# A change to a kernel

A Trainium2 kernel in Tile for eight cores. Each change is traced through the code before it is run; then its result is given, and at the end why.

## The inputs

From the reference program:

~~~python
kernel_name = 'mk_early_fusion_d1_tok_img1024_r4_9fe0ab'
~~~

The reference program's inputs, by name, type and shape, before any split over the cores:

~~~text
x: bfloat16 [64, 3, 224, 224]
txt: bfloat16 [64, 32, 256]
L0_tok_W_embed: bfloat16 [768, 256]
L0_tok_b_embed: bfloat16 [256]
L0_tok_pos_embed: bfloat16 [1, 196, 256]
L0_attn_Wq: bfloat16 [256, 256]
L0_attn_Wk: bfloat16 [256, 256]
L0_attn_Wv: bfloat16 [256, 256]
L0_attn_Wo: bfloat16 [256, 256]
L0_attn_bo: bfloat16 [256]
L0_ffn_w_up: bfloat16 [1024, 256]
L0_ffn_w_down: bfloat16 [256, 1024]
~~~

## The kernel

This version passes the check below.

~~~python
import concourse.bass as bass
import concourse.tile as tile
from concourse import mybir
from concourse.masks import make_identity
F32 = mybir.dt.float32
BF16 = mybir.dt.bfloat16
ACT = mybir.ActivationFunctionType
ALU = mybir.AluOpType
AX = mybir.AxisListType
ET = mybir.EngineType
NB = 8
S = 228
NI = 196
T0, T1 = 128, 100
TSZ = (T0, T1)
D = 256
H = 16
FF = 1024
LN_EPS = 1e-5
RMS_EPS = 1e-8
SHIFT = -46.0
RL_MIN, RL_MAX = 1e-33, 1e33
ALL8 = ("core_a", "core_b", "hbm")
def input_shard_spec():
    return {
        "x": (ALL8, None, None, None),
        "txt": (ALL8, None, None),
    }
ORDER = (
    "w0 a0 a0 a0 w1 w2 w3 a1 a0 a0 a1 b0 b0 u0 a1 a1 "
    "a1 b0 b1 b0 b0 v0 s0 u0 b1 u0 a2 b1 a2 v0 u0 s0 "
    "a2 a2 v0 b1 a3 v0 a3 s0 a2 s0 b0 d0 a4 b2 u0 a4 "
    "s1 b2 a3 a3 a3 b1 b1 d0 s1 b2 a5 b2 s1 s1 b3 b2 "
    "a5 b3 a4 b2 s2 e0 a4 a6 b3 a4 b3 s2 d1 a5 e0 a7 "
    "s2 a5 u0 b4 s2 d1 a6 v0 s3 d2 b4 a5 u0 b3 e0 b3 "
    "a6 s3 b4 b4 d2 e1 s3 b4 a7 s3 a6 e2 v0 b5 e0 s4 "
    "e1 c0 b4 b5 a7 e1 v0 s4 d3 b5 a6 b5 v0 e0 s4 d3 "
    "s4 v0 e1 b6 b5 s5 e0 b5 b6 d4 u0 e3 b6 s5 b6 e2 "
    "d4 e1 s5 u0 b6 d5 e2 s5 e3 s6 e4 e1 d5 a7 e2 a7 "
    "f0 f0 e3 e3 e5 e4 f1 f1 h0 e2 h0 b6 s6 e4 e3 b7 "
    "h1 e2 h1 s6 e3 d6 b7 f2 f2 h0 e5 e5 b7 f3 f3 s6 "
    "e4 b7 e5 h1 h2 e4 h2 s7 d6 e4 b7 h3 e6 h2 e5 s7 "
    "h3 s7 e6 s7 d7 e6 b7 e5 h3 e6 f4 f4 d7 e6 f5 f5 "
    "h4 e7 h4 e6 e7 e7 h4 h5 e7 f6 f6 h5 e7 e7 h5 h6 "
    "h6 f7 h6 f7 h7 h7 h7 "
)
def kernel(tc, ins, outs):
    nc = tc.nc
    x, txt = ins["x"], ins["txt"]
    out = outs[0]
    with (
        tc.sbuf_pool(name="const", bufs=1) as cp,
        tc.sbuf_pool(name="keep", bufs=1) as kp,
        tc.sbuf_pool(name="work", bufs=2) as wp,
        tc.psum_pool(name="ps_s", bufs=2) as ps_s,
        tc.psum_pool(name="ps_m", bufs=3) as ps_m,
        tc.psum_pool(name="ps_v", bufs=1) as ps_v,
    ):
        xs4 = [kp.tile([128, 8 * 2 * D], BF16, name=f"xt{i}") for i in range(4)]
        xv = [t[:, 0:14 * 224].rearrange("p (i w) -> p i w", i=14) for t in xs4]
        xs = [xv[b % 4] for b in range(NB)]
        we = cp.tile([128, 8, D], BF16, name="we")
        nc.vector.memset(we[96:128], 0.0)
        nc.vector.memset(xv[0][96:128], 0.0)
        nc.vector.memset(xv[1][96:128], 0.0)
        def x_part(eng, b, c, sh):
            src = x[b, c].rearrange("(i p) w -> p i w", p=16)
            if sh == 0:
                eng.dma_start(out=xs[b][c * 16:(c + 1) * 16, :, :], in_=src)
            else:
                eng.dma_start(out=xs[b][48 + c * 16:48 + (c + 1) * 16, :, 0:216], in_=src[:, :, 8:224])
        def load_x(b):
            for c in range(3):
                for sh in range(2):
                    x_part(nc.sync, b, c, sh)
        h = kp.tile([128, NB, 2, D], BF16, name="h")
        nc.vector.memset(h[64:128, :, 1, :], 0.0)
        nc.vector.memset(xv[2][96:128], 0.0)
        nc.vector.memset(xv[3][96:128], 0.0)
        wsrc = ins["L0_tok_W_embed"].rearrange("(cp s o) e -> s cp o e", s=2, o=8)
        nc.scalar.dma_start(out=we[0:48], in_=wsrc[0])
        x_part(nc.sync, 0, 0, 0)
        x_part(nc.gpsimd, 0, 0, 1)
        nc.scalar.dma_start(out=we[48:96], in_=wsrc[1])
        x_part(nc.sync, 0, 1, 0)
        x_part(nc.gpsimd, 0, 1, 1)
        x_part(nc.scalar, 0, 2, 1)
        x_part(nc.sync, 0, 2, 0)
        wraw = [cp.tile([128, 2, D], BF16, name="raw" + nm) for nm in "qkvo"]
        def load_w(eng, i):
            nm = ("L0_attn_Wq", "L0_attn_Wk", "L0_attn_Wv", "L0_attn_Wo")[i]
            eng.dma_start(out=wraw[i][:], in_=ins[nm].rearrange("(t p) d -> p t d", p=128))
        posb = cp.tile([128, 2, D], BF16, name="posb")
        pos = ins["L0_tok_pos_embed"]
        bb = cp.tile([128, D], BF16, name="bb")
        bo = cp.tile([128, D], BF16, name="bo")
        nc.sync.dma_start(out=posb[:, 0, :], in_=pos[0, 0:128, :])
        nc.sync.dma_start(out=posb[0:68, 1, :], in_=pos[0, 128:196, :])
        nc.sync.dma_start(out=bb[:], in_=ins["L0_tok_b_embed"][:].unsqueeze(0).to_broadcast([128, D]))
        nc.sync.dma_start(out=h[68:100, :, 1, :], in_=txt.rearrange("b t d -> t b d"))
        load_w(nc.scalar, 0)
        load_w(nc.scalar, 1)
        load_x(1)
        load_w(nc.scalar, 2)
        wu_raw = wp.tile([128, 8, D], BF16, name="wu_raw", tag="hg", bufs=3)
        nc.sync.dma_start(out=wu_raw[:], in_=ins["L0_ffn_w_up"].rearrange("(t p) d -> p t d", p=128))
        wd_raw = wp.tile([128, 2, FF], BF16, name="wd_raw", tag="wd", bufs=1)
        nc.sync.dma_start(out=wd_raw[:], in_=ins["L0_ffn_w_down"].rearrange("(t p) d -> p t d", p=128))
        load_x(2)
        load_w(nc.scalar, 3)
        nc.scalar.dma_start(out=bo[:], in_=ins["L0_attn_bo"][:].unsqueeze(0).to_broadcast([128, D]))
        load_x(3)
        ident = cp.tile([128, 128], BF16, name="ident")
        make_identity(nc, ident[:])
        ones_f = cp.tile([128, 128], F32, name="ones_f")
        nc.vector.memset(ones_f[:], 1.0)
        ones_b = cp.tile([128, 1], BF16, name="ones_b")
        nc.vector.memset(ones_b[:], 1.0)
        me = cp.tile([128, 2], F32, name="me")
        for par in range(2):
            nc.vector.tensor_reduce(out=me[:, par:par + 1], in_=ident[:].rearrange("p (a b c) -> p a b c", b=2, c=16)[:, :, par, :], axis=AX.XY, op=ALU.add)
        nhalf = cp.tile([128, 4], F32, name="nhalf")
        nc.vector.memset(nhalf[:], -0.5)
        phalf = cp.tile([128, 4], F32, name="phalf")
        nc.vector.memset(phalf[:], 0.5)
        vaug, p0s, p1s, hqs = [], [], [], []
        for i in range(2):
            v = kp.tile([128, 2, H, 32], BF16, name=f"vaug{i}")
            nc.gpsimd.memset(v[:, :, :, 16:32], 1.0)
            vaug.append(v)
            p = kp.tile([128, 2, 4, 2, 256], BF16, name=f"p0_{i}")
            nc.gpsimd.memset(p[:].rearrange("p c a r q -> p (c a r) q")[:, :, S:256], 1.0)
            p0s.append(p)
            p = kp.tile([128, 4, 4, 128], BF16, name=f"p1_{i}")
            nc.gpsimd.memset(p[:].rearrange("p a e q -> p (a e) q")[:, :, T1:128], 1.0)
            p1s.append(p)
            p = kp.tile([128, 8, 256], BF16, name=f"hq{i}")
            nc.gpsimd.memset(p[:, :, S:256], 1.0)
            hqs.append(p)
        rl = kp.tile([128, NB, 2, H], F32, name="rl")
        nc.vector.tensor_tensor(out=posb[:, 0, :], in0=posb[:, 0, :], in1=bb[:], op=ALU.add)
        nc.vector.tensor_tensor(out=posb[0:68, 1, :], in0=posb[0:68, 1, :], in1=bb[0:68, :], op=ALU.add)
        nc.scalar.preload_act_table_set("exp_and_others")
        wT = [cp.tile([128, 2, D], BF16, name=f"wT{i}") for i in range(4)]
        wqT, wkT, wvT, woT = wT
        wuT = cp.tile([128, 2, FF], BF16, name="wuT")
        wdT = cp.tile([128, 8, D], BF16, name="wdT")
        def attn_weight(i):
            pt = ps_m.tile([128, 2, D], BF16, name="mm")
            for dc in range(2):
                for oc in range(2):
                    nc.tensor.transpose(pt[:, dc, oc * 128:(oc + 1) * 128], wraw[i][:, oc, dc * 128:(dc + 1) * 128], ident[:])
            nc.scalar.copy(out=wT[i][:], in_=pt[:])
        def ternary(raw, nm, tag, bufs):
            yield
            red = cp.tile([128, 1], F32, name=nm + "red")
            junk = wp.tile(list(raw.shape), BF16, name=nm + "abs", tag=tag, bufs=bufs)
            nc.scalar.activation(out=junk[:], in_=raw[:], func=ACT.Abs, accum_out=red[:])
            yield
            ps = ps_m.tile([128, 1], F32, name="mm")
            nc.tensor.matmul(ps[:], ones_f[:], red[:], start=True, stop=True)
            thr = cp.tile([128, 2], F32, name=nm + "thr")
            k = 0.5 / (D * FF)
            nc.vector.tensor_scalar(out=thr[:, 0:1], in0=ps[:], scalar1=k, scalar2=None, op0=ALU.mult)
            nc.vector.tensor_scalar(out=thr[:, 1:2], in0=ps[:], scalar1=-k, scalar2=None, op0=ALU.mult)
            yield
            a = wp.tile(list(raw.shape), BF16, name=nm + "a", tag=tag, bufs=bufs)
            nc.vector.tensor_scalar(out=a[:], in0=raw[:], scalar1=thr[:, 0:1], scalar2=None, op0=ALU.is_gt)
            yield
            nc.vector.tensor_scalar(out=raw[:], in0=raw[:], scalar1=thr[:, 1:2], scalar2=None, op0=ALU.is_lt)
            yield
            nc.vector.tensor_tensor(out=a[:], in0=a[:], in1=raw[:], op=ALU.subtract)
            yield a
        def up_weights():
            for wu in ternary(wu_raw, "wu", "hg", 3):
                if not hasattr(wu, "shape"):
                    yield wu
            for dc in range(2):
                for q in range(2):
                    yield
                    pt = ps_m.tile([128, 512], BF16, name="mm")
                    for f in range(4):
                        nc.tensor.transpose(pt[:, f * 128:(f + 1) * 128], wu[:, q * 4 + f, dc * 128:(dc + 1) * 128], ident[:])
                    nc.scalar.copy(out=wuT[:, dc, q * 512:(q + 1) * 512], in_=pt[:])
        def down_weights():
            for wd in ternary(wd_raw, "wd", "wda", 1):
                if not hasattr(wd, "shape"):
                    yield wd
            for f in range(0, 8, 2):
                yield
                pt = ps_m.tile([128, 2, D], BF16, name="mm")
                for j in range(2):
                    for ec in range(2):
                        nc.tensor.transpose(pt[:, j, ec * 128:(ec + 1) * 128], wd[:, ec, (f + j) * 128:(f + j + 1) * 128], ident[:])
                nc.scalar.copy(out=wdT[:, f:f + 2, :], in_=pt[:])
        def stats(src, mv):
            for t in range(2):
                bs = wp.tile([128, 6], F32, name="bs", bufs=4)
                nc.vector.bn_stats(out=bs[:], in_=src[:, t, :])
                nc.vector.bn_aggr(out=mv[:, t, :], in_=bs[:])
        def normalize(src, mv, sc, xn):
            for t in range(2):
                nc.vector.tensor_scalar(out=xn[:, t, :], in0=src[:, t, :], scalar1=mv[:, t, 0:1], scalar2=sc[:, t:t + 1], op0=ALU.subtract, op1=ALU.mult)
        def transpose_tok(xn, dst, width):
            pt = ps_m.tile([128, 2, 256], BF16, name="mm")
            for t in range(2):
                for dc in range(2):
                    nc.tensor.transpose(pt[:, dc, t * 128:(t + 1) * 128], xn[:, t, dc * 128:(dc + 1) * 128], ident[:])
            nc.vector.tensor_copy(out=dst, in_=pt[:, :, 0:width])
        st1 = {}
        def stage_a(b, preload=True):
            yield
            hT = wp.tile([128, 2, NI], BF16, name="hT")
            for ec in range(2):
                ps = ps_m.tile([128, NI], F32, name="mm")
                for o in range(8):
                    rhs = xs[b].rearrange("p i (j o) -> p i j o", o=16)[:, :, :, o]
                    nc.tensor.matmul(ps[:].rearrange("p (i j) -> p i j", i=14), we[:, o, ec * 128:(ec + 1) * 128], rhs, start=(o == 0), stop=(o == 7))
                nc.scalar.copy(out=hT[:, ec, :], in_=ps[:])
                if preload and ec == 1 and b + 4 < NB:
                    load_x(b + 4)
                yield
            pt = ps_m.tile([128, 2, D], BF16, name="mm")
            for tt, n in ((0, 128), (1, 68)):
                for ec in range(2):
                    nc.tensor.transpose(pt[:n, tt, ec * 128:(ec + 1) * 128], hT[:, ec, tt * 128:tt * 128 + n], ident[:])
            for tt, n in ((0, 128), (1, 68)):
                nc.vector.tensor_tensor(out=h[:n, b, tt, :], in0=pt[:n, tt, :], in1=posb[:n, tt, :], op=ALU.add)
            yield
            mv = wp.tile([128, 2, 2], F32, name="mv", bufs=3)
            stats(h[:, b], mv)
            yield
            ve = wp.tile([128, 2], F32, name="ve", bufs=3)
            sc = wp.tile([128, 2], F32, name="sc", bufs=3)
            nc.gpsimd.tensor_scalar(out=ve[:], in0=mv[:, :, 1], scalar1=1.0, scalar2=LN_EPS, op0=ALU.mult, op1=ALU.add)
            nc.gpsimd.tensor_tensor(out=sc[:], in0=ve[:], in1=nhalf[:, 0:2], op=ALU.pow)
            st1[b] = (mv, sc)
        qkv = {}
        def stage_b(b):
            yield
            mv, sc = st1[b]
            xn = wp.tile([128, 2, D], BF16, name="xn", bufs=3)
            normalize(h[:, b], mv, sc, xn)
            yield
            xT = wp.tile([128, 2, 256], BF16, name="xT")
            transpose_tok(xn, xT[:], 256)
            yield
            qe = wp.tile([128, 2, S], BF16, name="qe")
            qo = wp.tile([128, 2, S], BF16, name="qo")
            kT = wp.tile([128, 2, 256], BF16, name="kT")
            va = vaug[b % 2]
            qkv[b] = (qe, qo, kT, va)
            pq = ps_m.tile([128, 2, S], F32, name="mm")
            for oc in range(2):
                for dc in range(2):
                    nc.tensor.matmul(pq[:, oc, :], wqT[:, dc, oc * 128:(oc + 1) * 128], xT[:, dc, 0:S], start=(dc == 0), stop=(dc == 1))
            nc.vector.tensor_scalar(out=qe[:], in0=pq[:], scalar1=me[:, 0:1], scalar2=None, op0=ALU.mult)
            nc.vector.tensor_scalar(out=qo[:], in0=pq[:], scalar1=me[:, 1:2], scalar2=None, op0=ALU.mult)
            yield
            pk = ps_m.tile([128, 2, 256], F32, name="mm")
            for oc in range(2):
                for dc in range(2):
                    nc.tensor.matmul(pk[:, oc, :], wkT[:, dc, oc * 128:(oc + 1) * 128], xT[:, dc, :], start=(dc == 0), stop=(dc == 1))
            nc.scalar.copy(out=kT[:], in_=pk[:])
            yield
            pv = ps_m.tile([128, 2, D], F32, name="mm")
            for tt in range(2):
                for dc in range(2):
                    nc.tensor.matmul(pv[:, tt, :], xT[:, dc, tt * 128:(tt + 1) * 128], wvT[:, dc, :], start=(dc == 0), stop=(dc == 1))
            nc.vector.tensor_copy(out=va[:, :, :, 0:16], in_=pv[:].rearrange("p t (h d) -> p t h d", d=16))
            yield
            nc.gpsimd.tensor_tensor(out=h[:, b], in0=h[:, b], in1=bo[:].unsqueeze(1).to_broadcast([128, 2, D]), op=ALU.add)
        def stage_s(b):
            yield
            qe, qo, kT, va = qkv[b]
            p0, p1 = p0s[b % 2], p1s[b % 2]
            for c in range(2):
                if c == 1:
                    yield
                sts = [ps_s.tile([128, 2, 512], F32, name="s") for _ in range(2)]
                for par, qq in ((0, qe), (1, qo)):
                    for a in range(4):
                        nc.tensor.matmul(sts[a // 2][:, a % 2, par * S:(par + 1) * S], kT[32 * a:32 * a + 32, c, 0:128], qq[32 * a:32 * a + 32, c, :], start=True, stop=True)
                for ap_ in range(2):
                    nc.scalar.activation(out=p0[:, c, ap_ * 2:ap_ * 2 + 2, :, 0:S], in_=sts[ap_][:, :, 0:2 * S].rearrange("p j (r q) -> p j r q", q=S), func=ACT.Exp, scale=0.25, bias=SHIFT)
                    dst = p0[:, c, ap_ * 2:ap_ * 2 + 2, :, 0:128].rearrange("p a r q -> p (a r) q")
                    nc.gpsimd.affine_select(out=dst, in_=dst, pattern=[[0, 4], [1, 128]], compare_op=ALU.is_ge, fill=0.0, base=0, channel_multiplier=-1)
            yield
            sts = [ps_s.tile([128, 2, 512], F32, name="s") for _ in range(2)]
            for c in range(2):
                for par, qq in ((0, qe), (1, qo)):
                    for a in range(4):
                        o = (c * 2 + par) * T1
                        nc.tensor.matmul(sts[a // 2][:, a % 2, o:o + T1], kT[32 * a:32 * a + 32, c, 128:256], qq[32 * a:32 * a + 32, c, 128:S], start=True, stop=True)
            for ap_ in range(2):
                nc.scalar.activation(out=p1[:, ap_ * 2:ap_ * 2 + 2, :, 0:T1], in_=sts[ap_][:, :, 0:4 * T1].rearrange("p j (e q) -> p j e q", q=T1), func=ACT.Exp, scale=0.25, bias=SHIFT)
            yield
            for ap_ in range(2):
                dst = p1[:, ap_ * 2:ap_ * 2 + 2, :, 0:T1].rearrange("p a e q -> p (a e) q")
                nc.gpsimd.affine_select(out=dst, in_=dst, pattern=[[0, 8], [1, T1]], compare_op=ALU.is_ge, fill=0.0, base=0, channel_multiplier=-1)
        ctxs = {}
        def stage_d(b):
            yield
            qe, qo, kT, va = qkv[b]
            p0, p1 = p0s[b % 2], p1s[b % 2]
            ctx = wp.tile([128, 2, D], BF16, name="ctx", bufs=3)
            for tt in range(2):
                if tt:
                    yield
                pc = ps_v.tile([128, H, 32], F32, name="pc")
                for hh in range(H):
                    c, a, par = hh // 8, (hh % 8) // 2, hh % 2
                    if tt == 0:
                        nc.tensor.matmul(pc[:, hh, :], p0[:, c, a, par, 0:128], va[:, 0, hh, :], start=True, stop=True)
                    else:
                        nc.tensor.matmul(pc[:, hh, :], p0[:, c, a, par, 128:256], va[:, 0, hh, :], start=True, stop=False)
                        nc.tensor.matmul(pc[:, hh, :], p1[:, a, c * 2 + par, :], va[:, 1, hh, :], start=False, stop=True)
                nc.vector.reciprocal(out=rl[:, b, tt, :], in_=pc[:, :, 16])
                nc.vector.tensor_tensor(out=ctx[:, tt, :].rearrange("p (h d) -> p h d", d=16), in0=pc[:, :, 0:16], in1=rl[:, b, tt, :].unsqueeze(2).to_broadcast([128, H, 16]), op=ALU.mult)
            ctxs[b] = ctx
        ffn_in = {}
        def stage_e(b):
            yield
            cT = wp.tile([128, 2, 256], BF16, name="cT")
            transpose_tok(ctxs[b], cT[:], 256)
            yield
            h2 = wp.tile([128, 2, D], F32, name="h2", bufs=6)
            po = ps_m.tile([128, 2, D], F32, name="mm")
            for tt in range(2):
                for cc in range(2):
                    nc.tensor.matmul(po[:, tt, :], cT[:, cc, tt * 128:(tt + 1) * 128], woT[:, cc, :], start=(cc == 0), stop=(cc == 1))
            nc.vector.tensor_tensor(out=h2[:], in0=po[:], in1=h[:, b], op=ALU.add)
            yield
            mv = wp.tile([128, 2, 2], F32, name="mv2", bufs=3)
            stats(h2, mv)
            yield
            sv = wp.tile([128, 2, 2], F32, name="sv", bufs=2)
            sq = wp.tile([128, 2, 2], F32, name="sq", bufs=2)
            sc = wp.tile([128, 2], F32, name="sc2", bufs=3)
            nc.gpsimd.tensor_scalar(out=sv[:, 0, :], in0=mv[:, :, 1], scalar1=1.0, scalar2=LN_EPS, op0=ALU.mult, op1=ALU.add)
            nc.gpsimd.tensor_scalar(out=sv[:, 1, :], in0=mv[:, :, 1], scalar1=1.0, scalar2=0.0, op0=ALU.mult, op1=ALU.add)
            nc.gpsimd.tensor_tensor(out=sq[:], in0=sv[:], in1=phalf[:].rearrange("p (a b) -> p a b", a=2), op=ALU.pow)
            yield
            nc.vector.scalar_tensor_tensor(out=sc[:], in0=sq[:, 0, :], scalar=RMS_EPS, in1=sq[:, 1, :], op0=ALU.mult, op1=ALU.add)
            nc.vector.reciprocal(out=sc[:], in_=sc[:])
            xn = wp.tile([128, 2, D], BF16, name="xn", bufs=3)
            normalize(h2, mv, sc, xn)
            yield
            x2T = wp.tile([128, 2, S], BF16, name="x2T", bufs=3)
            transpose_tok(xn, x2T[:], S)
            ffn_in[b] = (x2T, h2)
        hgs = {}
        cc_at = [None, None]
        bigs = [kp.tile([128, 8 * 2 * D], BF16, name=f"big{i}") for i in range(4)]
        def stage_f(b):
            yield
            x2T, h2 = ffn_in[b]
            hg = wp.tile([128, 8, S], BF16, name="hg", tag="hg", bufs=3)
            hgs[b] = hg
            hq = hqs[b % 2]
            for fp in range(2):
                if fp:
                    yield
                pu = ps_s.tile([128, 2, 512], F32, name="s")
                for j in range(2):
                    for k in range(2):
                        f = fp * 4 + j * 2 + k
                        for dc in range(2):
                            nc.tensor.matmul(pu[:, j, k * S:(k + 1) * S], wuT[:, dc, f * 128:(f + 1) * 128], x2T[:, dc, :], start=(dc == 0), stop=(dc == 1))
                g = hg[:, fp * 4:fp * 4 + 4]
                nc.scalar.activation(out=g.rearrange("p (j k) s -> p j (k s)", k=2), in_=pu[:, :, 0:2 * S], func=ACT.Gelu)
                q = hq[:, fp * 4:fp * 4 + 4, 0:S]
                if fp == 0:
                    nc.vector.tensor_tensor(out=q, in0=g, in1=g, op=ALU.mult)
                else:
                    nc.scalar.activation(out=q, in_=g, func=ACT.Square)
        def stage_h(b, send, flag=False):
            yield
            x2T, h2 = ffn_in[b]
            hg, hq = hgs[b], hqs[b % 2]
            pss = ps_v.tile([128, 2], F32, name="pc")
            for tt in range(2):
                for f in range(8):
                    nc.tensor.matmul(pss[:, tt:tt + 1], hq[:, f, tt * 128:(tt + 1) * 128], ones_b[:], start=(f == 0), stop=(f == 7))
            ss = wp.tile([128, 2], F32, name="ss")
            rs = wp.tile([128, 2], F32, name="rs")
            nc.vector.tensor_scalar(out=ss[:], in0=pss[:], scalar1=1.0 / FF, scalar2=None, op0=ALU.mult)
            nc.gpsimd.tensor_tensor(out=rs[:], in0=ss[:], in1=phalf[:, 0:2], op=ALU.pow)
            if flag:
                ok = wp.tile([128, NB * 2 * H], F32, name="ok", bufs=1)
                cnt = wp.tile([128, 1], F32, name="cnt", bufs=1)
                rlf = rl[:].rearrange("p b t h -> p (b t h)")
                nc.vector.tensor_scalar(out=ok[:], in0=rlf, scalar1=RL_MAX, scalar2=None, op0=ALU.is_le)
                nc.vector.scalar_tensor_tensor(out=ok[:], in0=rlf, scalar=RL_MIN, in1=ok[:], op0=ALU.is_ge, op1=ALU.mult)
                nc.vector.tensor_reduce(out=cnt[:], in_=ok[:], axis=AX.X, op=ALU.add)
                tot = ps_v.tile([128, 1], F32, name="pc")
                nc.tensor.matmul(tot[:], ones_f[:], cnt[:], start=True, stop=True)
            yield
            y = wp.tile([128, 2, D], BF16, name="y", bufs=3)
            nc.gpsimd.memset(y[96:128, 1, :], 0.0)
            if flag:
                nc.vector.tensor_scalar(out=y[96:128, 1, 0:1], in0=tot[96:128], scalar1=128.0 * NB * 2 * H - 0.5, scalar2=None, op0=ALU.is_ge)
            pd = ps_m.tile([128, 2, D], F32, name="mm")
            for tt, n in ((0, T0), (1, T1)):
                for f in range(8):
                    nc.tensor.matmul(pd[:n, tt, :], hg[:, f, tt * 128:tt * 128 + n], wdT[:, f, :], start=(f == 0), stop=(f == 7))
            nc.vector.tensor_scalar(out=rs[:], in0=rs[:], scalar1=RMS_EPS, scalar2=None, op0=ALU.add)
            nc.vector.reciprocal(out=rs[:], in_=rs[:])
            for tt, n in ((0, T0), (1, T1)):
                nc.vector.scalar_tensor_tensor(out=y[:n, tt, :], in0=pd[:n, tt, :], scalar=rs[:n, tt:tt + 1], in1=h2[:n, tt, :], op0=ALU.mult, op1=ALU.add)
            yield
            send(b, y)
        ov = out.rearrange("(r b) s d -> b s r d", r=8)
        def exchange(cc, sems, b, y, big, halves):
            bv = big[:].rearrange("p (r t d) -> p r t d", r=8, t=2)
            if halves:
                for tt, n in ((0, T0), (1, T1)):
                    dst = bv[:, :, tt, :]
                    inc = cc.remote_dma_broadcast_einops(dst, y[:, tt, :], remote_sem=sems[tt], repeat="R p f -> S p R f")
                    cc.wait_inc(sems[tt], inc, acquire=[dst])
                    nc.sync.dma_start(out=ov[b, tt * 128:tt * 128 + n], in_=bv[:n, :, tt, :])
            else:
                dst = big[:].rearrange("p (r f) -> p r f", r=8)
                inc = cc.remote_dma_broadcast_einops(dst, y[:].rearrange("p t d -> p (t d)"), remote_sem=sems[0], repeat="R p f -> S p R f")
                cc.wait_inc(sems[0], inc, acquire=[dst])
                nc.sync.dma_start(out=ov[b, 0:128], in_=bv[:, :, 0, :])
                nc.sync.dma_start(out=ov[b, 128:S], in_=bv[:T1, :, 1, :])
        def send(b, y):
            cc = cc_at[1]
            exchange(cc, cc.sems[b:b + 2], b, y, (bigs, xs4)[b // 4][b % 4], b == NB - 1)
            if b == NB - 1:
                cc_at[0].__exit__(None, None, None)
        def send_alone(b, y):
            big = bigs[b % 4]
            with tc.collective(replica_groups=[list(range(8))], shared_outs=[big[:]], sems=1) as cc:
                exchange(cc, cc.sems, b, y, big, False)
        def stage_s_true_max(b):
            yield
            qe, qo, kT, va = qkv[b]
            p0, p1 = p0s[b % 2], p1s[b % 2]
            for tt in range(2):
                n = TSZ[tt]
                for c in range(2):
                    sts = [ps_s.tile([128, 2, 512], F32, name="s") for _ in range(2)]
                    for par, qq in ((0, qe), (1, qo)):
                        for a in range(4):
                            nc.tensor.matmul(sts[a // 2][:n, a % 2, par * S:(par + 1) * S], qq[32 * a:32 * a + 32, c, tt * 128:tt * 128 + n], kT[32 * a:32 * a + 32, c, 0:S], start=True, stop=True)
                    for ap_ in range(2):
                        sf = wp.tile([128, 4, 256], F32, name="sf", tag="hg", bufs=3)
                        nc.vector.tensor_copy(out=sf[:n].rearrange("p (j r) k -> p j r k", r=2)[:, :, :, 0:S], in_=sts[ap_][:n, :, 0:2 * S].rearrange("p j (r k) -> p j r k", k=S))
                        nc.gpsimd.affine_select(out=sf[:n, :, 0:S], in_=sf[:n, :, 0:S], pattern=[[0, 4], [-1, S]], compare_op=ALU.is_ge, fill=-1e30, base=tt * 128, channel_multiplier=1)
                        nm = wp.tile([128, 4], F32, name="nm")
                        nc.vector.tensor_reduce(out=nm[:n], in_=sf[:n, :, 0:S], axis=AX.X, op=ALU.max)
                        nc.vector.tensor_scalar(out=nm[:n], in0=nm[:n], scalar1=-0.25, scalar2=None, op0=ALU.mult)
                        pb = wp.tile([128, 4, 256], BF16, name="pb", tag="wd", bufs=1)
                        nc.vector.memset(pb[:, :, S:256], 0.0)
                        for i in range(4):
                            nc.scalar.activation(out=pb[:n, i, 0:S], in_=sf[:n, i, 0:S], func=ACT.Exp, scale=0.25, bias=nm[:n, i:i + 1])
                        for kc in range(tt + 1):
                            pt = ps_m.tile([128, 4, 128], BF16, name="mm")
                            for i in range(4):
                                nc.tensor.transpose(pt[:, i, 0:n], pb[:n, i, kc * 128:(kc + 1) * 128], ident[:n, :n])
                            if kc == 0:
                                dst = p0[:, c, ap_ * 2:ap_ * 2 + 2, :, tt * 128:tt * 128 + n]
                            else:
                                dst = p1[:, ap_ * 2:ap_ * 2 + 2, c * 2:c * 2 + 2, 0:n]
                            nc.vector.tensor_copy(out=dst, in_=pt[:, :, 0:n].rearrange("p (j r) q -> p j r q", r=2))
        def true_max_pass():
            nc.vector.memset(h[64:128, :, 1, :], 0.0)
            nc.sync.dma_start(out=h[68:100, :, 1, :], in_=txt.rearrange("b t d -> t b d"))
            for i in range(4):
                nc.vector.memset(xv[i][96:128], 0.0)
            for b in range(NB):
                load_x(b)
                for stage in (stage_a(b, preload=False), stage_b(b), stage_s_true_max(b), stage_d(b), stage_e(b), stage_f(b), stage_h(b, send_alone)):
                    for _ in stage:
                        pass
        def open_exchange():
            yield
            cc_at[0] = tc.collective(replica_groups=[list(range(8))], shared_outs=[g[:] for g in (*bigs, *xs4)], sems=NB + 1)
            cc_at[1] = cc_at[0].__enter__()
        def prep(i):
            yield
            attn_weight(i)
        make = {
            "a": stage_a, "b": stage_b, "s": stage_s, "d": stage_d, "e": stage_e, "f": stage_f, "h": lambda b: stage_h(b, send, flag=b == NB - 1),
            "w": prep, "c": lambda i: open_exchange(), "u": lambda i: up_weights(), "v": lambda i: down_weights(),
        }
        running = {}
        with tc.manual_schedule(engines={ET.PE, ET.Activation, ET.DVE, ET.Pool, ET.SP}):
            for step in ORDER.split():
                if step not in running:
                    running[step] = make[step[0]](int(step[1:]))
                    next(running[step])
                next(running[step], None)
        flags = xs4[3][:].rearrange("p (r t d) -> p r t d", r=8, t=2)[:, :, 1, 0]
        pf = ps_v.tile([1, 8], F32, name="pc")
        nc.tensor.matmul(pf[:], ident[:, 127:128], flags, start=True, stop=True)
        good = cp.tile([1, 1], F32, name="good")
        nc.vector.tensor_reduce(out=good[:], in_=pf[:], axis=AX.X, op=ALU.add)
        good_i = cp.tile([1, 1], mybir.dt.int32, name="good_i")
        nc.vector.tensor_copy(out=good_i[:], in_=good[:])
        n_good = nc.values_load(good_i[0:1, 0:1], min_val=0, max_val=8)
        with tc.If(n_good < 8):
            true_max_pass()
~~~

## The check

Each version is built for the chip and then run in the instruction-level simulator with its race detector on. The run must end, and the outputs must be finite and agree with the reference within bounds. A version can fail by a data race, a semaphore race, a deadlock, NaN or inf, wrong values, a read of memory that it has not written, or a refusal by the build. The simulator fills memory that was never written with NaN and refuses most reads of bytes that still belong to an earlier tile. Tile gives a tile its slot at its first write; tiles of one tag take their slots in the order in which the code first writes them, while other ready work may be reordered; a deadlock over slots is found when the kernel is built. The race detector takes semaphore waits and drains, with what follows from them, as order. Queue order serves between TensorE's matmuls and transposes, except in the row-tile case below; on another engine it does not order a compute instruction's write after an earlier compute instruction's read, whatever the distance. It also counts as data races, when nothing orders them, two engines on one PSUM bank and 32-partition quadrant, reads included; two matmuls from different row tiles of one tiling mode into one bank and quadrant; and two Pool instructions in which different Q7 cores both read or both write the same 16 partitions, the cores being counted from each operand's start partition. A wait on an engine's compute instruction covers its earlier compute instructions. Most reads of SBUF or PSUM bytes last written under another tensor's name are refused, padding included.

## Change 1, to the kernel above

~~~diff
--- before.py
+++ after.py
@@ -1,7 +1,9 @@
 import concourse.bass as bass
 import concourse.tile as tile
 from concourse import mybir
+from concourse.libnrt import PhysicalAddress, logical_to_physical_core_id
 from concourse.masks import make_identity
+from concourse.replica_groups import get_dma_mask_from_physical
 F32 = mybir.dt.float32
 BF16 = mybir.dt.bfloat16
 ACT = mybir.ActivationFunctionType
@@ -27,22 +29,22 @@
         "txt": (ALL8, None, None),
     }
 ORDER = (
-    "w0 a0 a0 a0 w1 w2 w3 a1 a0 a0 a1 b0 b0 u0 a1 a1 "
-    "a1 b0 b1 b0 b0 v0 s0 u0 b1 u0 a2 b1 a2 v0 u0 s0 "
-    "a2 a2 v0 b1 a3 v0 a3 s0 a2 s0 b0 d0 a4 b2 u0 a4 "
-    "s1 b2 a3 a3 a3 b1 b1 d0 s1 b2 a5 b2 s1 s1 b3 b2 "
-    "a5 b3 a4 b2 s2 e0 a4 a6 b3 a4 b3 s2 d1 a5 e0 a7 "
-    "s2 a5 u0 b4 s2 d1 a6 v0 s3 d2 b4 a5 u0 b3 e0 b3 "
-    "a6 s3 b4 b4 d2 e1 s3 b4 a7 s3 a6 e2 v0 b5 e0 s4 "
-    "e1 c0 b4 b5 a7 e1 v0 s4 d3 b5 a6 b5 v0 e0 s4 d3 "
-    "s4 v0 e1 b6 b5 s5 e0 b5 b6 d4 u0 e3 b6 s5 b6 e2 "
-    "d4 e1 s5 u0 b6 d5 e2 s5 e3 s6 e4 e1 d5 a7 e2 a7 "
-    "f0 f0 e3 e3 e5 e4 f1 f1 h0 e2 h0 b6 s6 e4 e3 b7 "
-    "h1 e2 h1 s6 e3 d6 b7 f2 f2 h0 e5 e5 b7 f3 f3 s6 "
-    "e4 b7 e5 h1 h2 e4 h2 s7 d6 e4 b7 h3 e6 h2 e5 s7 "
-    "h3 s7 e6 s7 d7 e6 b7 e5 h3 e6 f4 f4 d7 e6 f5 f5 "
-    "h4 e7 h4 e6 e7 e7 h4 h5 e7 f6 f6 h5 e7 e7 h5 h6 "
-    "h6 f7 h6 f7 h7 h7 h7 "
+    "a0 w0 a0 a0 w1 w2 a0 w3 a0 b0 a1 a1 u0 b0 a1 a1 "
+    "b0 a1 b0 u0 v0 s0 b1 b0 b1 u0 a2 a2 s0 v0 a2 b1 "
+    "a2 a2 v0 b2 b1 a3 s1 a3 b0 b1 a4 v0 s0 a3 b2 a4 "
+    "a3 s0 d0 s1 b2 b2 a4 a3 v0 d0 s1 a4 a4 s1 a5 b3 "
+    "a5 s2 a5 b2 b3 d1 e0 a5 b1 s2 b3 b3 b4 a5 b2 d1 "
+    "s2 s2 a6 u0 b3 b4 s3 d2 e0 a6 b5 b4 s3 b5 d2 e1 "
+    "b4 e0 s3 b3 e2 a6 b4 e0 s3 d3 v0 s4 a7 a6 a6 b5 "
+    "b5 s4 v0 u0 d3 b5 u0 b4 s4 e1 u0 s4 b6 a7 e0 s5 "
+    "b5 b6 a7 e1 d4 v0 v0 e0 s5 e3 a7 b6 b6 e2 s5 a7 "
+    "b7 d4 b6 s5 u0 b6 e1 s6 b7 c0 d5 u0 e4 b7 e1 s6 "
+    "e3 d5 b7 e2 s6 e3 s6 e1 e2 e4 e5 f0 d6 f0 b7 e2 "
+    "e3 b7 f1 f1 h0 e3 h0 h1 h0 s7 e4 e5 d6 e2 e4 e3 "
+    "e5 s7 h1 e4 h1 e5 f2 f2 d7 f3 f3 h2 h2 s7 e5 h2 "
+    "e4 e6 h3 h3 e6 e6 e5 f4 s7 f4 h3 e6 d7 e6 f5 e7 "
+    "h4 h4 e6 f5 e7 e7 h4 f6 f6 h5 h5 e7 h5 h6 e7 e7 "
+    "h6 h6 g0 g0 f7 f7 h7 h7 h7 "
 )
 def kernel(tc, ins, outs):
     nc = tc.nc
@@ -77,6 +79,8 @@
         nc.vector.memset(h[64:128, :, 1, :], 0.0)
         nc.vector.memset(xv[2][96:128], 0.0)
         nc.vector.memset(xv[3][96:128], 0.0)
+        nc.gpsimd.memset(xs4[3][:, 14 * 224:], 0.0)
+        nc.gpsimd.memset(xv[3][:, :, 216:224], 0.0)
         wsrc = ins["L0_tok_W_embed"].rearrange("(cp s o) e -> s cp o e", s=2, o=8)
         nc.scalar.dma_start(out=we[0:48], in_=wsrc[0])
         x_part(nc.sync, 0, 0, 0)
@@ -138,6 +142,8 @@
             nc.gpsimd.memset(p[:, :, S:256], 1.0)
             hqs.append(p)
         rl = kp.tile([128, NB, 2, H], F32, name="rl")
+        flag = kp.tile([128, 16], BF16, name="flag")
+        flags = kp.tile([128, 8, 16], BF16, name="flags")
         nc.vector.tensor_tensor(out=posb[:, 0, :], in0=posb[:, 0, :], in1=bb[:], op=ALU.add)
         nc.vector.tensor_tensor(out=posb[0:68, 1, :], in0=posb[0:68, 1, :], in1=bb[0:68, :], op=ALU.add)
         nc.scalar.preload_act_table_set("exp_and_others")
@@ -374,7 +380,7 @@
                     nc.vector.tensor_tensor(out=q, in0=g, in1=g, op=ALU.mult)
                 else:
                     nc.scalar.activation(out=q, in_=g, func=ACT.Square)
-        def stage_h(b, send, flag=False):
+        def stage_h(b, send):
             yield
             x2T, h2 = ffn_in[b]
             hg, hq = hgs[b], hqs[b % 2]
@@ -386,20 +392,9 @@
             rs = wp.tile([128, 2], F32, name="rs")
             nc.vector.tensor_scalar(out=ss[:], in0=pss[:], scalar1=1.0 / FF, scalar2=None, op0=ALU.mult)
             nc.gpsimd.tensor_tensor(out=rs[:], in0=ss[:], in1=phalf[:, 0:2], op=ALU.pow)
-            if flag:
-                ok = wp.tile([128, NB * 2 * H], F32, name="ok", bufs=1)
-                cnt = wp.tile([128, 1], F32, name="cnt", bufs=1)
-                rlf = rl[:].rearrange("p b t h -> p (b t h)")
-                nc.vector.tensor_scalar(out=ok[:], in0=rlf, scalar1=RL_MAX, scalar2=None, op0=ALU.is_le)
-                nc.vector.scalar_tensor_tensor(out=ok[:], in0=rlf, scalar=RL_MIN, in1=ok[:], op0=ALU.is_ge, op1=ALU.mult)
-                nc.vector.tensor_reduce(out=cnt[:], in_=ok[:], axis=AX.X, op=ALU.add)
-                tot = ps_v.tile([128, 1], F32, name="pc")
-                nc.tensor.matmul(tot[:], ones_f[:], cnt[:], start=True, stop=True)
             yield
             y = wp.tile([128, 2, D], BF16, name="y", bufs=3)
             nc.gpsimd.memset(y[96:128, 1, :], 0.0)
-            if flag:
-                nc.vector.tensor_scalar(out=y[96:128, 1, 0:1], in0=tot[96:128], scalar1=128.0 * NB * 2 * H - 0.5, scalar2=None, op0=ALU.is_ge)
             pd = ps_m.tile([128, 2, D], F32, name="mm")
             for tt, n in ((0, T0), (1, T1)):
                 for f in range(8):
@@ -410,19 +405,43 @@
                 nc.vector.scalar_tensor_tensor(out=y[:n, tt, :], in0=pd[:n, tt, :], scalar=rs[:n, tt:tt + 1], in1=h2[:n, tt, :], op0=ALU.mult, op1=ALU.add)
             yield
             send(b, y)
+        def range_flag():
+            yield
+            ok = wp.tile([128, NB * 2 * H], F32, name="ok", bufs=1)
+            cnt = wp.tile([128, 1], F32, name="cnt", bufs=1)
+            rlf = rl[:].rearrange("p b t h -> p (b t h)")
+            nc.vector.tensor_scalar(out=ok[:], in0=rlf, scalar1=RL_MAX, scalar2=None, op0=ALU.is_le)
+            nc.vector.scalar_tensor_tensor(out=ok[:], in0=rlf, scalar=RL_MIN, in1=ok[:], op0=ALU.is_ge, op1=ALU.mult)
+            nc.vector.tensor_reduce(out=cnt[:], in_=ok[:], axis=AX.X, op=ALU.add)
+            tot = ps_v.tile([128, 1], F32, name="pc")
+            nc.tensor.matmul(tot[:], ones_f[:], cnt[:], start=True, stop=True)
+            nc.vector.tensor_scalar(out=flag[:], in0=tot[:].to_broadcast([128, 16]), scalar1=128.0 * NB * 2 * H - 0.5, scalar2=None, op0=ALU.is_ge)
+            yield
+            cc = cc_at[1]
+            inc = cc.remote_dma_broadcast_einops(flags[:], flag[:], remote_sem=cc.sems[NB + 1], repeat="R p f -> S p R f")
+            cc.wait_inc(cc.sems[NB + 1], inc, acquire=[flags[:]])
         ov = out.rearrange("(r b) s d -> b s r d", r=8)
+        def everyone(cc, sem, dst, src):
+            inc = cc.remote_dma_broadcast_einops(dst, src, remote_sem=sem, repeat="R p f -> S p R f")
+            cc.wait_inc(sem, inc, acquire=[dst])
+        def gather(cc, sem, dst, src):
+            for arm in tc.SwitchCoreId([ET.Pool], n=128):
+                me = arm.logical % 8
+                root = logical_to_physical_core_id(arm.logical - me, arm.node_id_4)
+                to = PhysicalAddress.from_phys(root)
+                mask = get_dma_mask_from_physical(arm.pa.phys, root)
+                cc.remote_dma(dst[:, me, :], src, remote_sem=sem, pid=to.pnc, routing_id=to.rid, dma_engine_mask=mask)
+                if me == 0:
+                    senders = [logical_to_physical_core_id(arm.logical + r, arm.node_id_4) for r in range(8)]
+                    cc.wait_inc(sem, sum(bin(get_dma_mask_from_physical(p, root)).count("1") for p in senders), acquire=[dst])
         def exchange(cc, sems, b, y, big, halves):
             bv = big[:].rearrange("p (r t d) -> p r t d", r=8, t=2)
             if halves:
                 for tt, n in ((0, T0), (1, T1)):
-                    dst = bv[:, :, tt, :]
-                    inc = cc.remote_dma_broadcast_einops(dst, y[:, tt, :], remote_sem=sems[tt], repeat="R p f -> S p R f")
-                    cc.wait_inc(sems[tt], inc, acquire=[dst])
+                    gather(cc, sems[tt], bv[:, :, tt, :], y[:, tt, :])
                     nc.sync.dma_start(out=ov[b, tt * 128:tt * 128 + n], in_=bv[:n, :, tt, :])
             else:
-                dst = big[:].rearrange("p (r f) -> p r f", r=8)
-                inc = cc.remote_dma_broadcast_einops(dst, y[:].rearrange("p t d -> p (t d)"), remote_sem=sems[0], repeat="R p f -> S p R f")
-                cc.wait_inc(sems[0], inc, acquire=[dst])
+                everyone(cc, sems[0], big[:].rearrange("p (r f) -> p r f", r=8), y[:].rearrange("p t d -> p (t d)"))
                 nc.sync.dma_start(out=ov[b, 0:128], in_=bv[:, :, 0, :])
                 nc.sync.dma_start(out=ov[b, 128:S], in_=bv[:T1, :, 1, :])
         def send(b, y):
@@ -477,14 +496,14 @@
                         pass
         def open_exchange():
             yield
-            cc_at[0] = tc.collective(replica_groups=[list(range(8))], shared_outs=[g[:] for g in (*bigs, *xs4)], sems=NB + 1)
+            cc_at[0] = tc.collective(replica_groups=[list(range(8))], shared_outs=[flags[:]] + [g[:] for g in (*bigs, *xs4)], sems=NB + 2)
             cc_at[1] = cc_at[0].__enter__()
         def prep(i):
             yield
             attn_weight(i)
         make = {
-            "a": stage_a, "b": stage_b, "s": stage_s, "d": stage_d, "e": stage_e, "f": stage_f, "h": lambda b: stage_h(b, send, flag=b == NB - 1),
-            "w": prep, "c": lambda i: open_exchange(), "u": lambda i: up_weights(), "v": lambda i: down_weights(),
+            "a": stage_a, "b": stage_b, "s": stage_s, "d": stage_d, "e": stage_e, "f": stage_f, "h": lambda b: stage_h(b, send),
+            "w": prep, "c": lambda i: open_exchange(), "g": lambda i: range_flag(), "u": lambda i: up_weights(), "v": lambda i: down_weights(),
         }
         running = {}
         with tc.manual_schedule(engines={ET.PE, ET.Activation, ET.DVE, ET.Pool, ET.SP}):
@@ -493,11 +512,8 @@
                     running[step] = make[step[0]](int(step[1:]))
                     next(running[step])
                 next(running[step], None)
-        flags = xs4[3][:].rearrange("p (r t d) -> p r t d", r=8, t=2)[:, :, 1, 0]
-        pf = ps_v.tile([1, 8], F32, name="pc")
-        nc.tensor.matmul(pf[:], ident[:, 127:128], flags, start=True, stop=True)
         good = cp.tile([1, 1], F32, name="good")
-        nc.vector.tensor_reduce(out=good[:], in_=pf[:], axis=AX.X, op=ALU.add)
+        nc.vector.tensor_reduce(out=good[:], in_=flags[0:1, :, 0:1].rearrange("p r f -> p (r f)"), axis=AX.X, op=ALU.add)
         good_i = cp.tile([1, 1], mybir.dt.int32, name="good_i")
         nc.vector.tensor_copy(out=good_i[:], in_=good[:])
         n_good = nc.values_load(good_i[0:1, 0:1], min_val=0, max_val=8)
~~~

### Trace

1. The hunks in order.
   - Imports: `PhysicalAddress`, `logical_to_physical_core_id`, `get_dma_mask_from_physical`.
   - `ORDER`: every step reordered, with `g0` added.
   - Two Pool memsets on `xs4[3]`: columns 3136 to 4095, and columns 216:224 of each of 14 rows.
   - New `flag` [128,16] and `flags` [128,8,16], both BF16 in `kp`.
   - `stage_h` loses its flag block; `range_flag` takes it over, with `ps_v` tag `pc` and `sems[NB + 1]`.
   - `everyone` wraps the old broadcast. `gather` sends to one root and is used for b=7 on sems 7 and 8.
   - `open_exchange`: `flags` joins shared_outs, and the semaphores go from 9 to 10.
   - Tail: the identity matmul is replaced by a reduce over `flags`.

2. Counts in `ORDER`. A first mention runs two `next` calls, so each mention is one segment. Segments needed: a 5, b 6, s 4, d 2, e 6, f 2, h 3, g 2, u 9, v 9. `u0` and `v0` each occur 9 times, `h7` 3, `e7` 6, `b7` 6, `s7` 4. The ninth `u0` precedes `f0`, and the ninth `v0` precedes `h0`. Nothing is left unfinished.

3. Does any consumer run before its producer in the new order? `s0` follows four `b0`, so `kT` exists. `s1` follows the fourth `b1`. `d0` follows the fourth `s0` and the fifth `b0`. The odd one is `d7`, whose first mention follows only two `s7`. With tt=0 it reads `p0[:, c, a, par, 0:128]` and `va[:, 0]`. Segments 1 and 2 of `s7` write `p0` for c=0 and c=1, so the operands are complete. The second `d7` reads `p1` and comes after the fourth `s7`. Closed.

4. Are the in-place double buffers overwritten before their readers? `vaug[0]` is rewritten by the fifth `b2`, after both `d0`. The fifth `b3` follows the second `d1`, the fifth `b4` both `d2`, the fifth `b5` both `d3`, and `b6` and `b7` follow `d4` and `d5`. `p0s[0]` is rewritten by `s2` after `d0`; `s3` follows `d1`, and `s7` follows `d5`. `hqs[0]` is rewritten by `f2` after `h0` has run three times; `f7` writes `hqs[1]` after `h5`. All hold.

5. Slot cycles.
   - `hg` has 3 slots. `wu_raw`, `wuabs` and `wua` come first; `f3` needs `h0`, `f4` needs `h1`, `f7` needs `h4`. Each is earlier.
   - `x2T` has 3 slots: the sixth `e3` needs `f0`, and the sixth `e7` needs `f4`; both are earlier.
   - `h2` has 6 slots: e6 and e7 need `h0` and `h1` finished, and they are.
   - `ctx`: `d3` follows the first `e0`, and `d7` follows the first `e4`.
   - `mv2`: the third `e4` follows the sixth `e1`, and the third `e5` the sixth `e2`.
   - `xn`: b segment 1 to 2 and e segment 5 to 6 overlap by at most three tiles.

   No cycle is found.

6. Is the exchange opened too early? `open_exchange` offers `xs4` to peers. The last local reads are in `a7` segments 1 and 2. All five `a7` precede `c0`, and all `a6` too. The first `h0` follows `c0`. Remote writes therefore land after the image reads, under the collective's entry.

7. Memsets. The Pool writes of `xs4[3]` precede `load_x(3)` in code. The DMA for rows 48 to 95 writes only columns 0:216, and the overlap of the DMA for rows 0 to 47 with the memset is a dependency that Tile tracks. The two Pool memsets cover disjoint columns and both start at partition 0, so the same Q7 cores serve the same partitions. DVE zeroed `xv[3][96:128]`, which the second memset overlaps; that is a write-after-write between engines, ordered the same way.

8. `range_flag`. `g0` comes after both `d7`, so `rl[:, 7]` is written; lanes 100 to 127 of tt=1 get finite values from the padding. `tot` is a DVE read of PSUM with a broadcast step of 0 into 16 BF16 SBUF columns. PSUM is only read there, and the Trainium skill's PSUM page allows a VectorE read of any dtype. Its matmul and `pc` slot lie inside one segment. `flag` is written in full before the send. The target is `flags` [128,8,16] with `repeat="R p f -> S p R f"`, the form of the big exchanges. All cores send and wait on `sems[9]`. Indices: b=0..6 use sems 0..6, b=7 uses 7 and 8, the flag uses 9; ten are allocated. No sharing.

9. `gather`: who sends and who waits? For each arm `root` is logical core `arm.logical - me`, and the sender writes `dst[:, me, :]` there. Eight senders write eight disjoint slices of 256 elements. Only `me == 0` waits, for the sum of the popcounts of the senders' masks. That is one increment per engine used, computed by the same function as each sender's `dma_engine_mask`. Sem 7 takes only tt=0 and sem 8 only tt=1, so no other increment can satisfy either wait. Non-root cores wait for nothing, so no cycle exists. How `remote_dma` counts is not printed; no line contradicts the sum.

10. Names: `me` in `gather` is local, and `stage_b` still sees the tile `me`. `flag` and `flags` are no longer shadowed by a parameter or a later assignment.

11. Non-root output. `nc.sync.dma_start(out=ov[b, ...], in_=bv[:n, :, tt, :])` runs on all cores, and on seven of them `xs4[3]` holds no result. Are those bytes written? Rows 0:48 columns 0:3136 come from x. Rows 48:96 come from x up to 216 and the memset for 216:224. Rows 96:128 come from DVE, and columns 3136:4096 from Pool. All 4096 columns are written under the same name, so there is no NaN or unwritten read. The values are image data, so those seven cores' own `out` for b=7 is wrong there. Core 0 writes complete, correct rows. Whether the check compares any core but the first is not printed. The memsets serve exactly these otherwise unused bytes.

12. Does the root read before data arrives? The SP DMA follows the Pool wait with `acquire=[dst]`, and the read is bounded to that `tt`. The rows of y sent at tt=1 include 100:128, zeroed by `nc.gpsimd.memset(y[96:128, 1, :], 0.0)`.

13. Tail. `flags[0:1, :, 0:1]` has r step 16, count 8, and f count 1; merging (r f) is a single dimension of step 16. A rearrange that rejects the merge would refuse the build, but the size-one dimension makes it expressible. The reduce sums eight ones into F32, giving 8, so the fallback is skipped. Every core holds the same flags, so no core diverges. The removed matmul leaves no wait behind.

14. SBUF growth is 32 + 256 bytes per partition plus padding; that is small.

15. Weighing: no race, slot cycle or unwritten read was found. The riskiest access is the non-root read of `xs4[3]`, closed by the two memsets as to its bytes. Its values matter only if every core's output is compared, which stays the main doubt. The forecast is a pass, with wrong values as the chief alternative.

Verdict before the run: it passes the check (chance of passing: 70 in 100).

### Result

The version passed the check.

## Why change 1 passed

A near version read memory that it had not written, or went out of bounds:

~~~text
concourse.bass_interp.WorkerFailure: Worker process crashed during simulation: 1 (exit code 1), 2 (exit code 1), 3 (exit code 1), 4 (exit code 1), 5 (exit code 1), 6 (exit code 1), 7 (exit code 1), 8 (exit code 1)
Worker 1 raised RuntimeError: Attempt to read data for sbuf tensor flags_204 (id: 36) accessed memory that's uninitialized
(The other workers' errors are in this exception's `raised`, and on stderr.)
~~~

From that version to this one (the hunks that bear on the fault; 2 others are left out):

~~~diff
--- before.py
+++ after.py
@@ -30,20 +30,20 @@
     }
 ORDER = (
-    "w0 a0 a0 a0 w1 w2 w3 a1 a0 a0 a1 b0 b0 u0 a1 a1 "
-    "a1 b0 b1 b0 b0 v0 s0 u0 b1 u0 a2 b1 a2 v0 u0 s0 "
-    "a2 a2 v0 b1 a3 v0 a3 s0 a2 s0 b0 d0 a4 b2 u0 a4 "
-    "s1 b2 a3 a3 a3 b1 b1 d0 s1 b2 a5 b2 s1 s1 b3 b2 "
-    "a5 b3 a4 b2 s2 e0 a4 a6 b3 a4 b3 s2 d1 a5 e0 a7 "
-    "s2 a5 u0 b4 s2 d1 a6 v0 s3 d2 b4 a5 u0 b3 e0 b3 "
-    "a6 s3 b4 b4 d2 e1 s3 b4 a7 s3 a6 e2 v0 b5 e0 s4 "
-    "e1 c0 b4 b5 a7 e1 v0 s4 d3 b5 a6 b5 v0 e0 s4 d3 "
-    "s4 v0 e1 b6 b5 s5 e0 b5 b6 d4 u0 e3 b6 s5 b6 e2 "
-    "d4 e1 s5 u0 b6 d5 e2 s5 e3 s6 e4 e1 d5 a7 e2 a7 "
-    "f0 f0 e3 e3 e5 e4 f1 f1 h0 e2 h0 b6 s6 e4 e3 b7 "
-    "h1 e2 h1 s6 e3 d6 b7 f2 f2 h0 e5 e5 b7 f3 f3 s6 "
-    "e4 b7 e5 h1 h2 e4 h2 s7 d6 e4 b7 h3 e6 h2 e5 s7 "
-    "h3 s7 e6 s7 d7 e6 b7 e5 h3 e6 f4 f4 d7 e6 f5 f5 "
-    "h4 e7 h4 e6 e7 e7 h4 h5 e7 f6 f6 h5 e7 e7 h5 h6 "
-    "h6 f7 h6 f7 h7 h7 h7 "
+    "a0 w0 a0 a0 w1 w2 a0 w3 a0 b0 a1 a1 u0 b0 a1 a1 "
+    "b0 a1 b0 u0 v0 s0 b1 b0 b1 u0 a2 a2 s0 v0 a2 b1 "
+    "a2 a2 v0 b2 b1 a3 s1 a3 b0 b1 a4 v0 s0 a3 b2 a4 "
+    "a3 s0 d0 s1 b2 b2 a4 a3 v0 d0 s1 a4 a4 s1 a5 b3 "
+    "a5 s2 a5 b2 b3 d1 e0 a5 b1 s2 b3 b3 b4 a5 b2 d1 "
+    "s2 s2 a6 u0 b3 b4 s3 d2 e0 a6 b5 b4 s3 b5 d2 e1 "
+    "b4 e0 s3 b3 e2 a6 b4 e0 s3 d3 v0 s4 a7 a6 a6 b5 "
+    "b5 s4 v0 u0 d3 b5 u0 b4 s4 e1 u0 s4 b6 a7 e0 s5 "
+    "b5 b6 a7 e1 d4 v0 v0 e0 s5 e3 a7 b6 b6 e2 s5 a7 "
+    "b7 d4 b6 s5 u0 b6 e1 s6 b7 c0 d5 u0 e4 b7 e1 s6 "
+    "e3 d5 b7 e2 s6 e3 s6 e1 e2 e4 e5 f0 d6 f0 b7 e2 "
+    "e3 b7 f1 f1 h0 e3 h0 h1 h0 s7 e4 e5 d6 e2 e4 e3 "
+    "e5 s7 h1 e4 h1 e5 f2 f2 d7 f3 f3 h2 h2 s7 e5 h2 "
+    "e4 e6 h3 h3 e6 e6 e5 f4 s7 f4 h3 e6 d7 e6 f5 e7 "
+    "h4 h4 e6 f5 e7 e7 h4 f6 f6 h5 h5 e7 h5 h6 e7 e7 "
+    "h6 h6 g0 g0 f7 f7 h7 h7 h7 "
 )
 def kernel(tc, ins, outs):
~~~

The near version broke at the new `flags` tile. The tail now reads it directly: `nc.vector.tensor_reduce(out=good[:], in_=flags[0:1, :, 0:1].rearrange("p r f -> p (r f)"), ...)`. Nothing initialises `flags` where it is allocated. Its only writer is the broadcast in the second segment of `range_flag`, and that generator runs only when `ORDER` holds a `g` step.

The passing `ORDER` ends `h6 h6 g0 g0 f7 f7 h7 h7 h7`. The first `g0` computes `flag`, the second sends it. `cc.wait_inc(cc.sems[NB + 1], inc, acquire=[flags[:]])` then makes the later reduce wait for the full count. `g0` also follows both `d7`, so `rl` is complete for all eight batches.

The near version kept the old `ORDER`, which has no `g` step at all. `range_flag` was never created, nothing wrote `flags`, and the reduce met unwritten bytes. All eight workers crashed, and worker 1's message names that tensor: `flags_204 ... accessed memory that's uninitialized`. The reading instruction is not named, but the tail reduce is the only printed reader. The rule, that a read of unwritten memory is refused, comes from the check and the message.

On a chip. No chip run of this version is shown, and a pass in the simulator leaves that open.

The trace in hindsight. The forecast was right. Steps 2 and 8 decided it: `g` needs two segments, `g0` occurs twice after both `d7`, and the broadcast fills `flags`. Step 15 nevertheless named the `xs4[3]` read as riskiest; the near run's message names `flags`.

Step 12 is false in "The SP DMA follows the Pool wait": `cc.wait_inc` by default executes nothing, and the DMA itself waits through `acquire=[dst]`. Step 9 is false in "Only `me == 0` waits" and "Non-root cores wait for nothing": that arm only declares the count, the DMA after the join waits for the largest total, and the join pads the other arms.

Step 11 left open whether the other cores' rows matter, and step 9 how `remote_dma` counts; the pass settles both for this check only.

To carry over. When a block moves out of an always-run stage into its own step of a hand-written order, count that step's mentions against its segments and confirm that they come before the first read of the buffer it alone writes.
